# A change to a kernel

A Trainium2 kernel in Tile for eight cores. Each change is traced through the code before it is run; then its result is given, and at the end why.

## The inputs

From the reference program:

~~~python
kernel_name = 'mk_prb_d2_jaxref_r8_9c1601'
~~~

The reference program's inputs, by name, type and shape, before any split over the cores:

~~~text
L0_attn_hidden_states: bfloat16 [2, 1024, 256]
L0_attn_q_w: bfloat16 [256, 256]
L0_attn_q_b: bfloat16 [256]
L0_attn_k_w: bfloat16 [256, 256]
L0_attn_k_b: bfloat16 [256]
L0_attn_v_w: bfloat16 [256, 256]
L0_attn_v_b: bfloat16 [256]
L0_attn_o_w: bfloat16 [256, 256]
L0_attn_o_b: bfloat16 [256]
L0_ffn_W_up: bfloat16 [1024, 256]
L0_ffn_W_gate: bfloat16 [1024, 256]
L0_ffn_W_down: bfloat16 [256, 1024]
L1_attn_q_w: bfloat16 [256, 256]
L1_attn_k_w: bfloat16 [256, 256]
L1_attn_v_w: bfloat16 [256, 256]
L1_attn_q_b: bfloat16 [256]
L1_attn_k_b: bfloat16 [256]
L1_attn_v_b: bfloat16 [256]
L1_attn_out_w: bfloat16 [256, 256]
L1_attn_out_b: bfloat16 [256]
L1_ffn_SU_ug: bfloat16 [256]
L1_ffn_SU_dp: bfloat16 [1024]
L1_ffn_Wscale_ug: bfloat16 [2048]
L1_ffn_Wscale_dp: bfloat16 [256]
L1_ffn_W_up: bfloat16 [1024, 256]
L1_ffn_W_gate: bfloat16 [1024, 256]
L1_ffn_W_down: bfloat16 [256, 1024]
~~~

## The kernel

This version passes the check below.

~~~python
import ml_dtypes
import numpy as np
from concourse import mybir
import concourse.bass as bass
AF = mybir.ActivationFunctionType
OP = mybir.AluOpType
AX = mybir.AxisListType
BF = mybir.dt.bfloat16
F32 = mybir.dt.float32
ALL = ("core_a", "core_b", "hbm")
GROUPS = [list(range(8))]
def input_shard_spec():
    spec = {"L0_attn_hidden_states": ("core_a", ("core_b", "hbm"), None)}
    for n in ("L0_attn_q_w", "L0_attn_k_w", "L0_attn_v_w", "L0_attn_o_w",
              "L1_attn_q_w", "L1_attn_k_w", "L1_attn_v_w", "L1_attn_out_w",
              "L0_ffn_W_up", "L0_ffn_W_gate",
              "L1_ffn_W_up", "L1_ffn_W_gate", "L1_ffn_W_down"):
        spec[n] = (ALL, None)
    spec["L0_ffn_W_down"] = (None, ALL)
    spec["L1_ffn_Wscale_dp"] = (ALL,)
    return spec
def _hadamard(n):
    h = np.ones((1, 1), np.float32)
    while h.shape[0] < n:
        h = np.block([[h, h], [h, -h]])
    return h.astype(np.float32)
def kernel(tc, ins, outs):
    nc = tc.nc
    V, S, G, PE, SP = nc.vector, nc.scalar, nc.gpsimd, nc.tensor, nc.sync
    out = outs[0]
    of = out[:, :, :].flatten_outer_dims()
    p = np.arange(128)
    h128 = _hadamard(128)
    eye = np.eye(128, dtype=np.float32)
    blk = (p[:, None] // 16 == p[None, :] // 16).astype(np.float32)
    cst_a = nc.inline_tensor(np.concatenate([eye, -eye], 1).astype(ml_dtypes.bfloat16), name="cst_a")
    rep = ((p[:, None] % 32 == 16) & (p[:, None] // 32 == p[None, :] // 32)).astype(np.float32)
    cst_b = nc.inline_tensor(np.concatenate([blk, h128, -h128, rep], 1).astype(ml_dtypes.bfloat16), name="cst_b")
    inv = 1.0 / 10000.0 ** (np.arange(0, 16, 2, dtype=np.float32) / 16)
    ang = np.arange(1024, dtype=np.float32)[None, :] * inv[p % 8][:, None].astype(np.float32)
    sgn = np.where(p % 16 < 8, -1.0, 1.0)[:, None]
    rope = np.zeros((128, 4, 2, 256), np.float32)
    rope[:, :, 0, :] = np.cos(ang).reshape(128, 4, 256)
    rope[:, :, 1, :] = (np.sin(ang) * sgn).reshape(128, 4, 256)
    rope_d = nc.inline_tensor(rope.transpose(1, 0, 2, 3).copy(), name="rope_tab")
    ET = mybir.EngineType
    with tc.sbuf_pool(name="sb", bufs=1) as sb, \
            tc.manual_schedule(engines={ET.PE, ET.Activation, ET.DVE, ET.Pool, ET.SP}):
        def T(shape, dt, name):
            return sb.tile(shape, dt, name=name)
        def mm(o, l, r, first, last=False):
            PE.matmul(o, lhsT=l, rhs=r, start=first, stop=last, skip_group_check=True)
        def fl(ap):
            return ap.rearrange("p a b -> p (a b)")
        LQ, LK, SHIFT = 745.0, 330.0, 45.0
        gshape = {"efl": [128, 8, 6], "ekr": [128, 8, 512], "easum": [128, 8, 3], "e0": [128, 8, 8, 32], "e2u": [128, 8, 256], "e2g": [128, 8, 256],
                  "ekv": [128, 8, 34], "e2b": [128, 8, 256], "e1": [128, 12, 8, 32], "e3a": [128, 8, 512], "ek0": [128, 8, 256],
                  "ev": [128, 8, 512], "ek1": [128, 8, 256], "e3b": [128, 8, 256], "fin0": [128, 8, 256],
                  "fin1": [128, 8, 256], "fin2": [128, 8, 256]}
        gat = {n: T(sh, F32 if n in ("easum", "ekv", "efl") else BF, n) for n, sh in gshape.items()}
        cctx = tc.collective(replica_groups=GROUPS, shared_outs=[t[:] for t in gat.values()], sems=len(gat))
        cc = cctx.__enter__()
        gsem = dict(zip(gat, cc.sems))
        def bcast(n, src, pat="R p f -> S p R f", dst=None):
            dst = gat[n][:] if dst is None else dst
            cc.remote_dma_broadcast_einops(dst, src, remote_sem=gsem[n], repeat=pat)
            cc.wait_inc(gsem[n], 16, acquire=[dst])
        u0 = T([128, 3, 256], BF, "u0")
        SP.dma_start(out=u0[:, 0, :], in_=ins["L0_ffn_W_up"][:, :])
        SP.dma_start(out=u0[:, 1, :], in_=ins["L0_ffn_W_gate"][:, :])
        SP.dma_start(out=u0[:, 2, :].rearrange("p (t e) -> p t e", t=2),
                     in_=ins["L0_ffn_W_down"][:, :].rearrange("(t p) e -> p t e", p=128))
        ca = T([128, 256], BF, "ca")
        SP.dma_start(out=ca[:], in_=cst_a[:, :])
        wn0 = T([128, 256], BF, "wn0")
        x = T([128, 2, 256], BF, "x")
        SP.dma_start(out=x[:], in_=ins["L0_attn_hidden_states"][0, :, :].rearrange("(t p) d -> p t d", p=128))
        for i, n in enumerate(("q", "k", "v", "o")):
            (SP, SP, G, G)[i].dma_start(out=wn0[32 * i:32 * i + 32, :], in_=ins[f"L0_attn_{n}_w"][:, :])
        cbm = T([128, 512], BF, "cbm")
        ident, nident = ca[:, 0:128], ca[:, 128:256]
        mask, had, nhad = cbm[:, 0:128], cbm[:, 128:256], cbm[:, 256:384]
        rowb = T([128, 8, 256], BF, "rowb")
        V.memset(rowb[:], 0.0)
        rows = {}
        for i, n in enumerate(("L0_attn_k_b", "L0_attn_v_b", "L0_attn_q_b", "L0_attn_o_b", "L1_attn_k_b",
                               "L1_attn_v_b", "L1_attn_q_b", "L1_attn_out_b")):
            rows[n] = rowb[:, i, :]
        def row_dma(n):
            SP.dma_start(out=rows[n][0:1, :], in_=ins[n][:].unsqueeze(0))
        for n in ("L0_attn_k_b", "L0_attn_v_b", "L0_attn_q_b"):
            row_dma(n)
        wn1 = T([128, 256], BF, "wn1")
        for i, n in enumerate(("q", "k", "v", "out")):
            SP.dma_start(out=wn1[32 * i:32 * i + 32, :], in_=ins[f"L1_attn_{n}_w"][:, :])
        u1 = T([128, 2, 256], BF, "u1")
        brA = T([12, 128], BF, "brA")
        SP.dma_start(out=cbm[:], in_=cst_b[:, :])
        SP.dma_start(out=brA[2:4, :], in_=ins["L1_ffn_SU_ug"][:].rearrange("(t p) -> t p", t=2))
        SP.dma_start(out=brA[4:12, :], in_=ins["L1_ffn_SU_dp"][:].rearrange("(t p) -> t p", t=8))
        SP.dma_start(out=u1[:, 0, :], in_=ins["L1_ffn_W_up"][:, :])
        SP.dma_start(out=u1[:, 1, :], in_=ins["L1_ffn_W_gate"][:, :])
        for n in ("L0_attn_o_b", "L1_attn_k_b", "L1_attn_q_b", "L1_attn_v_b"):
            row_dma(n)
        pid_sp = SP.partition_id()
        cs = T([128, 2, 256], F32, "cs")
        pos = SP.snap(pid_sp % 4)
        SP.dma_start(out=cs[:].unsqueeze(0).rearrange("a p b c -> p a b c"),
                     in_=rope_d[bass.ds(pos, 1), :, :, :].rearrange("a p b c -> p a b c"))
        d1 = T([32, 1024], BF, "d1")
        SP.dma_start(out=d1[:], in_=ins["L1_ffn_W_down"][:, :])
        dsc = T([32, 1], BF, "dsc")
        SP.dma_start(out=dsc[:], in_=ins["L1_ffn_Wscale_dp"][:].unsqueeze(1))
        row_dma("L1_attn_out_b")
        wrm = T([128, 512], BF, "wrm")
        V.memset(wrm[:], 0.0)
        ones = T([128, 256], BF, "ones")
        V.memset(ones[:], 0.0)
        V.memset(ones[0:1, :], 1.0)
        rsw = T([128, 2, 256], BF, "rsw")
        V.memset(rsw[:], 0.0)
        onesf = T([128, 128], F32, "onesf")
        V.memset(onesf[:], 1.0)
        pwr = T([128, 2], F32, "pwr")
        V.memset(pwr[:], -0.5)
        epsc = T([128, 1], F32, "epsc")
        V.memset(epsc[:], 1e-6)
        shift = T([128, 1], F32, "shift")
        V.memset(shift[:], -SHIFT)
        tiny = T([128, 256], BF, "tiny")
        G.memset(tiny[:], 1e-36)
        va = T([128, 2, 2, 130], BF, "va")
        V.memset(va[:, :, :, 128:130], 1.0)
        pid_v = V.partition_id()
        b4 = V.snap((pid_v // 4) * 4)
        b41 = V.snap((pid_v // 4) * 4 + 1)
        dum = T([128, 1], F32, "dum")
        S.activation(dum[:], epsc[:], AF.Exp)
        psa = tc.psum_pool(name="psa", bufs=1)
        pa = psa.__enter__()
        nps = [0]
        def PS(bank, shape, dt, name):
            nps[0] += 1
            return pa.tile(shape, dt, name=name, tag=f"p{nps[0]}", bufs=1, offset=2048 * bank)
        def warm(n, cols=512, bank=7):
            w = PS(bank, [128, 512], F32, "w")
            for _ in range(n):
                mm(w[:, 0:cols], wrm[:, 0:128], wrm[:, 0:cols], True, True)
        asum = T([128, 3], F32, "asum")
        ajunk = T([128, 3, 256], BF, "ajunk")
        for i in range(3):
            S.activation(ajunk[:, i, :], u0[:, i, :], AF.Abs, accum_out=asum[:, i:i + 1])
        easum = gat["easum"]
        bcast("easum", asum[:])
        ln = {}
        def ln_stat(src, tag, t):
            if t == 0:
                ln[tag] = (T([128, 2, 2], F32, f"mv{tag}"), T([128, 2], F32, f"ve{tag}"), T([128, 2], F32, f"rs{tag}"))
            mv, ve, rs = ln[tag]
            st = T([128, 6], F32, f"st{tag}{t}")
            V.bn_stats(out=st[:], in_=src[t])
            V.bn_aggr(out=mv[:, t, :], in_=st[:])
            V.tensor_scalar(ve[:, t:t + 1], mv[:, t, 1:2], 1e-5, None, OP.add)
            G.tensor_tensor(rs[:, t:t + 1], ve[:, t:t + 1], pwr[:, 0:1], OP.pow)
        def ln_apply(src, tag, mid=None):
            mv, _, rs = ln[tag]
            xn = T([128, 2, 256], BF, f"xn{tag}")
            xt = T([128, 2, 256], BF, f"xt{tag}")
            pt = [PS((3, 4)[kt], [128, 2, 128], BF, f"pt{tag}{kt}") for kt in range(2)]
            for t in range(2):
                V.tensor_scalar(xn[:, t, :], src[t], mv[:, t, 0:1], rs[:, t:t + 1], OP.subtract, OP.mult)
                for kt in range(2):
                    PE.transpose(pt[kt][:, t, :], xn[:, t, 128 * kt:128 * kt + 128], ident)
                if t == 0 and mid:
                    mid()
            S.copy(xt[:, 0, :], fl(pt[0][:]))
            V.tensor_copy(xt[:, 1, :], fl(pt[1][:]))
            return xt
        xs = [x[:, t, :] for t in range(2)]
        warm(6)
        pw0 = PS(0, [128, 2, 128], BF, "pw0")
        for kt in range(2):
            PE.transpose(pw0[:, kt, :], wn0[:, 128 * kt:128 * kt + 128], ident)
        wt0 = T([128, 256], BF, "wt0")
        S.copy(wt0[:], fl(pw0[:]))
        e0 = gat["e0"]
        bcast("e0", wt0[:].rearrange("p (a c) -> p a c", c=32), "R p a c -> S p a R c")
        e0v = e0[:].rearrange("p (k m) r c -> p k m (r c)", k=2)
        ln_stat(xs, "0", 0)
        ln_stat(xs, "0", 1)
        warm(1)
        pas = PS(1, [128, 24], F32, "pas")
        mm(pas[:], onesf[:], fl(easum[:]), True, True)
        warm(5)
        tsum = T([128, 3], F32, "tsum")
        V.tensor_reduce(tsum[:], pas[:].rearrange("p (r c) -> p c r", c=3), AX.X, OP.add)
        scl = T([128, 3], F32, "scl")
        V.tensor_scalar(scl[:], tsum[:], 1.0 / 262144.0, 1e-8, OP.mult, OP.add)
        thr = T([128, 2, 3], F32, "thr")
        V.tensor_scalar(thr[:, 0, :], scl[:], 0.5, None, OP.mult)
        V.tensor_scalar(thr[:, 1, :], scl[:], -0.5, None, OP.mult)
        hs0 = thr[:, 0, 0:1]
        tq = T([128, 3, 2, 256], BF, "tq")
        wt2 = T([128, 3, 256], BF, "wt2")
        qps = {}
        def quant_a(i, bank):
            V.tensor_scalar(tq[:, i, 0, :], u0[:, i, :], thr[:, 0, i:i + 1], None, OP.is_gt)
            V.tensor_scalar(tq[:, i, 1, :], u0[:, i, :], thr[:, 1, i:i + 1], None, OP.is_lt)
            pw2 = qps[i] = PS(bank, [128, 2, 128], F32, "pw2")
            for h in range(2):
                mm(pw2[:, h, :], tq[:, i, 0, 128 * h:128 * h + 128], ident, h == 0)
                mm(pw2[:, h, :], tq[:, i, 1, 128 * h:128 * h + 128], nident, False, True)
        def quant_b(i):
            S.copy(wt2[:, i, :], fl(qps[i][:]))
            if i < 2:
                bcast(("e2u", "e2g")[i], wt2[:, i, :])
        quant_a(0, 2)
        quant_b(0)
        xt0 = ln_apply(xs, "0")
        e2 = [gat["e2u"][:].rearrange("p r (k c) -> p r k c", k=2), gat["e2g"][:].rearrange("p r (k c) -> p r k c", k=2)]
        e2b = gat["e2b"]
        h0 = T([128, 8, 256], BF, "h0")
        th = T([128, 4, 512], BF, "th")
        ta = T([128, 4, 512], BF, "ta")
        gg = T([128, 4, 512], BF, "gg")
        def ffn0_mm(i, fp, bank):
            pf = PS(bank, [128, 2, 256], F32, "pf")
            for f in range(2):
                for kt in range(2):
                    mm(pf[:, f, :], e2[i][:, 2 * fp + f, kt, :], xt0[:, kt, :], kt == 0 and f == 0, kt == 1)
            return pf
        ups = {}
        def ffn0_up(fp, bank):
            pf = ffn0_mm(0, fp, bank)
            S.activation(th[:, fp, :], fl(pf[:]), AF.Tanh, scale=hs0)
            ups[fp] = pf
        def ffn0_ta(fp):
            V.scalar_tensor_tensor(ta[:, fp, :], th[:, fp, :], 1.0, fl(ups[fp][:]), OP.add, OP.mult)
        def ffn0_gate_a(fp, bank):
            pf = ffn0_mm(1, fp, bank)
            S.activation(gg[:, fp, :], fl(pf[:]), AF.Copy, scale=cprod[:])
        def ffn0_gate_b(fp):
            V.tensor_tensor(fl(h0[:, 2 * fp:2 * fp + 2, :]), ta[:, fp, :], gg[:, fp, :], OP.mult)
        pk = [PS((1, 7)[t], [128, 256], F32, f"pk{t}") for t in range(2)]
        pv0 = PS(3, [128, 2, 256], F32, "pv0")
        mk = T([128, 2, 256], F32, "mk")
        kp = T([128, 2, 256], BF, "kp")
        for t in range(2):
            mm(pk[t][:], ones[:, 0:128], rows["L0_attn_k_b"], True)
            for kt in range(2):
                mm(pk[t][:], xt0[:, kt, 128 * t:128 * t + 128], e0v[:, kt, 1, :], False, kt == 1)
            S.activation(mk[:, t, :], pk[t][:], AF.Relu, scale=-1.0)
        quant_a(1, 5)
        quant_b(1)
        quant_a(2, 6)
        for t in range(2):
            mm(pv0[:, t, :], ones[:, 0:128], rows["L0_attn_v_b"], t == 0)
            for kt in range(2):
                mm(pv0[:, t, :], xt0[:, kt, 128 * t:128 * t + 128], e0v[:, kt, 2, :], False, kt == 1)
        for t in range(2):
            S.activation(mk[:, t, :], mk[:, t, :], AF.Exp, scale=-1.0)
            V.scalar_tensor_tensor(kp[:, t, :], pk[t][:], 0.0, mk[:, t, :], OP.max, OP.add)
        S.copy(va[:, :, :, 0:128], pv0[:].rearrange("p t (m c) -> p t m c", m=2))
        quant_b(2)
        par = T([128, 2], F32, "par")
        pm = mask.rearrange("p (a b) -> p a b", b=32)
        for e in range(2):
            V.tensor_reduce(par[:, e:e + 1], pm[:, :, 16 * e:16 * e + 1].rearrange("p a b -> p (a b)"), AX.X, OP.max)
        pid_g = G.partition_id()
        wsc = ins["L1_ffn_Wscale_ug"][:].rearrange("(a r p) -> a r p", a=2, r=8)
        G.dma_start(out=brA[0:2, :].unsqueeze(1), in_=wsc[:, bass.ds(pid_g, 1), :])
        cprod = T([128, 1], F32, "cprod")
        ffn0_up(0, 2)
        ffn0_up(1, 0)
        G.tensor_scalar(cprod[:], scl[:, 0:1], scl[:, 1:2], scl[:, 2:3], OP.mult, OP.mult)
        G.tensor_scalar(cprod[:], cprod[:], 0.5, None, OP.mult)
        pw1 = PS(3, [128, 2, 128], BF, "pw1")
        for kt in range(2):
            PE.transpose(pw1[:, kt, :], wn1[:, 128 * kt:128 * kt + 128], ident)
        wt1 = T([128, 2, 192], BF, "wt1")
        S.copy(wt1[:, :, 0:128], pw1[:])
        wsrc = pw1[:, :, 0:64].rearrange("p k (g a d) -> p k g a d", a=2, d=8)
        wsv = wt1[:, :, 128:192].rearrange("p k (g a d) -> p k g a d", a=2, d=8)
        for a in range(2):
            S.copy(wsv[:, :, :, a, :], wsrc[:, :, :, 1 - a, :])
        pc = PS(1, [128, 2, 130], F32, "pc")
        for t in range(2):
            for m in range(2):
                mm(pc[:, m, :], kp[:, t, 128 * m:128 * m + 128], va[:, t, m, :], m == 0 and t == 0, t == 1)
        kvm = T([128, 2, 128], F32, "kvm")
        V.tensor_tensor(kvm[:], pc[:, :, 0:128], mask.unsqueeze(1).to_broadcast([128, 2, 128]), OP.mult)
        kvs = T([128, 2, 17], F32, "kvs")
        V.tensor_copy(kvs[:, :, 16:17], pc[:, :, 128:129])
        V.tensor_reduce(kvs[:, :, 0:16], kvm[:].rearrange("p m (h e) -> p m e h", h=8), AX.X, OP.add)
        ekv = gat["ekv"]
        bcast("ekv", fl(kvs[:]))
        bcast("e2b", wt2[:, 2, :])
        e1 = gat["e1"]
        e1v = e1[:].rearrange("p (k m) r c -> p k m (r c)", k=2)
        bcast("e1", wt1[:].rearrange("p a (m c) -> p (a m) c", c=32), "R p a c -> S p a R c")
        ffn0_ta(0)
        warm(1, 512, 6)
        ffn0_ta(1)
        pq = PS(4, [128, 2, 256], F32, "pq")
        for m in range(2):
            mm(pq[:, m, :], rows["L0_attn_q_b"][:, 128 * m:128 * m + 128], ones[:, :], m == 0)
            for kt in range(2):
                mm(pq[:, m, :], e0v[:, kt, 0, 128 * m:128 * m + 128], xt0[:, kt, :], False, kt == 1)
        mq = T([128, 2, 256], F32, "mq")
        rq = T([128, 2, 256], F32, "rq")
        qp = T([128, 2, 256], BF, "qp")
        S.activation(mq[:], pq[:], AF.Relu, scale=-1.0)
        warm(1, 256, 6)
        ffn0_up(2, 5)
        S.activation(mq[:], mq[:], AF.Exp, scale=-1.0)
        S.activation(rq[:], pq[:], AF.Relu)
        G.tensor_tensor(fl(qp[:]), fl(rq[:]), fl(mq[:]), OP.add)
        warm(1, 512, 6)
        ffn0_ta(2)
        ffn0_up(3, 3)
        warm(1, 512, 6)
        pcb = PS(7, [128, 12], BF, "pcb")
        PE.transpose(pcb[:], brA[:], ident[0:12, 0:12])
        cb = T([128, 12], F32, "cb")
        S.copy(cb[:], pcb[:])
        su_ug, su_dp = cb[:, 2:4], cb[:, 4:12]
        du = T([128, 2, 128], BF, "du")
        for i in range(2):
            G.tensor_scalar(du[:, i, :], ident, cb[:, i:i + 1], (1.0 / 32.0, 1.0 / 16.0)[i], OP.mult, OP.mult)
        dscf = T([32, 1], F32, "dscf")
        G.tensor_scalar(dscf[:], dsc[:], 1.0 / 32.0, None, OP.mult)
        dd = T([32, 32], BF, "dd")
        G.tensor_scalar(dd[:], ident[0:32, 0:32], dscf[:], None, OP.mult)
        for i, n in enumerate(("L1_attn_k_b", "L1_attn_q_b")):
            for a in range(2):
                G.tensor_copy(rsw[0:1, i, :].rearrange("p (g a d) -> p g a d", a=2, d=8)[:, :, a, :],
                              rows[n][0:1, :].rearrange("p (g a d) -> p g a d", a=2, d=8)[:, :, 1 - a, :])
        ffn0_gate_a(0, 2)
        ffn0_gate_a(1, 0)
        ffn0_gate_a(2, 5)
        y0 = [PS((6, 7)[t], [128, 256], F32, f"y0{t}") for t in range(2)]
        for t in range(2):
            mm(y0[t][:], ones[:, 0:128], rows["L0_attn_o_b"], True)
            mm(y0[t][:], ident, x[:, t, :], False)
        def ffn0_down(fs, ts=(0, 1)):
            for f in fs:
                for t in ts:
                    mm(y0[t][:], h0[:, f, 128 * t:128 * t + 128], e2b[:, f, :], False, f == 7)
        kvt = T([128, 34], F32, "kvt")
        V.tensor_reduce(kvt[:], ekv[:, bass.ds(b4, 4), :].rearrange("p r f -> p f r"), AX.X, OP.add)
        kbd = T([128, 2, 8, 17], BF, "kbd")
        V.tensor_tensor(kbd[:], mask.rearrange("p (h e) -> p h e", h=8)[:, :, 0].unsqueeze(1).unsqueeze(3).to_broadcast([128, 2, 8, 17]),
                        kvt[:].rearrange("p (m f) -> p m f", m=2).unsqueeze(2).to_broadcast([128, 2, 8, 17]), OP.mult)
        ffn0_ta(3)
        ffn0_gate_b(0)
        an = T([128, 2, 256], BF, "an")
        rz0 = T([128, 2, 16], F32, "rz0")
        pn = []
        for t in range(2):
            pn.append(PS((1, 4)[t], [128, 16, 17], F32, f"pn{t}"))
            for m in range(2):
                mm(pn[t][:, 8 * m:8 * m + 8, :], qp[:, m, 128 * t:128 * t + 128], kbd[:, m, :, :], m == 0, True)
        ffn0_gate_a(3, 3)
        for t in range(2):
            V.tensor_scalar(rz0[:, t, :], pn[t][:, :, 16], 1e-6, None, OP.add)
        ffn0_gate_b(1)
        for t in range(2):
            V.reciprocal(rz0[:, t, :], rz0[:, t, :])
        for t in range(2):
            V.tensor_tensor(an[:, t, :].rearrange("p (h e) -> p h e", h=16), pn[t][:, :, 0:16],
                            rz0[:, t, :].unsqueeze(2).to_broadcast([128, 16, 16]), OP.mult)
        ffn0_down(range(2))
        pu1 = PS(0, [128, 4, 128], F32, "pu1")
        for i in range(2):
            for kt in range(2):
                mm(pu1[:, 2 * i + kt, :], u1[:, i, 128 * kt:128 * kt + 128], du[:, i, :], i == 0 and kt == 0, True)
        ut = T([128, 4, 128], BF, "ut")
        S.copy(ut[:], pu1[:])
        utv = ut[:].rearrange("p (i k) c -> p i k c", i=2)
        ffn0_down(range(2, 4))
        pat = PS(1, [128, 2, 256], BF, "pat")
        for t in range(2):
            for m in range(2):
                PE.transpose(pat[:, m, 128 * t:128 * t + 128], an[:, t, 128 * m:128 * m + 128], ident)
        ffn0_gate_b(2)
        ffn0_gate_b(3)
        at0 = T([128, 2, 256], BF, "at0")
        V.tensor_copy(at0[:], pat[:])
        ffn0_down(range(4, 6))
        for t in range(2):
            ffn0_down(range(6, 8), (t,))
            for m in range(2):
                mm(y0[t][:], at0[:, m, 128 * t:128 * t + 128], e0v[:, m, 3, :], False, m == 1)
        pd1 = PS(5, [128, 8, 32], F32, "pd1")
        for t in range(8):
            mm(pd1[:, t, :], d1[:, 128 * t:128 * t + 128], dd[:], t == 0, True)
        dt_ = T([128, 256], BF, "dt_")
        S.copy(dt_[:], fl(pd1[:]))
        ph1 = PS(2, [128, 2, 2, 128], F32, "ph1")
        for k2 in range(2):
            for kt in range(2):
                mm(ph1[:, :, k2, :], nhad if (k2 == 1 and kt == 1) else had, utv[:, :, kt, :], k2 == 0 and kt == 0, kt == 1)
        wt3 = T([128, 2, 2, 128], BF, "wt3")
        for k2 in range(2):
            S.activation(wt3[:, :, k2, :], ph1[:, :, k2, :], AF.Copy, scale=su_ug[:, k2:k2 + 1])
        e3a = gat["e3a"]
        e3av = e3a[:].rearrange("p r (i k c) -> p r i k c", i=2, k=2)
        ys = [y0[t][:] for t in range(2)]
        ln_stat(ys, "1", 0)
        ln_stat(ys, "1", 1)
        bcast("e3a", wt3[:].rearrange("p a b c -> p (a b c)"))
        vb = T([128, 8, 16, 32], BF, "vb")
        G.memset(vb[:, :, :, 16:32], 0.0)
        G.memset(vb[:, :, :, 16:17], 1.0)
        warm(2, 512, 0)
        wa = T([128, 256], F32, "wa")
        def down_first():
            warm(1, 512, 0)
            ph2 = PS(0, [128, 256], F32, "ph2")
            mm(ph2[:], had, dt_[:], True, True)
            S.copy(wa[:], ph2[:])
            proj_b(pq0, 0, "L1_attn_q_b", 0)
        x1 = T([128, 2, 256], F32, "x1")
        def half(pp, j):
            return pp[j][:] if isinstance(pp, list) else pp[:, j, :]
        def proj_b(pp, mi, n, m):
            bs = (rows[n], rsw[:, 1 - mi, :])
            for j in range(2):
                mm(half(pp, j), bs[j][:, 128 * m:128 * m + 128], ones[:, :], j == 0 or isinstance(pp, list))
        def proj(pp, mi, m):
            for j, mm_ in enumerate((mi, mi + 4)):
                for kt in range(2):
                    mm(half(pp, j), e1v[:, kt, mm_, 128 * m:128 * m + 128], xt1[:, kt, :], False, kt == 1)
        pk0 = [PS((5, 1)[j], [128, 256], F32, f"pk0{j}") for j in range(2)]
        pq0 = PS(2, [128, 2, 256], F32, "pq0")
        proj_b(pk0, 1, "L1_attn_k_b", 0)
        xt1 = ln_apply(ys, "1", down_first)
        kT = T([128, 2, 256], BF, "kT")
        qT = T([128, 2, 256], BF, "qT")
        ek = [gat["ek0"], gat["ek1"]]
        ev = gat["ev"]
        def rope_a(pp):
            ra = sb.tile([128, 2, 256], F32, name="ra", tag="ra", bufs=2)
            V.tensor_tensor(ra[:], pp[:], cs[:], OP.mult)
            return ra
        def ropes(dst, pp, m):
            ra = sb.tile([128, 2, 256], F32, name="ra", tag="ra", bufs=2)
            if isinstance(pp, list):
                for j in range(2):
                    V.tensor_tensor(ra[:, j, :], pp[j][:], cs[:, j, :], OP.mult)
            else:
                V.tensor_tensor(ra[:], pp[:], cs[:], OP.mult)
            V.tensor_tensor(dst[:, m, :], ra[:, 0, :], ra[:, 1, :], OP.add)
        sq = T([128, 2, 2, 256], BF, "sq")
        kg = T([128, 2, 256], BF, "kg")
        pair = []
        def norms(m, i, bank):
            if m == 0:
                n2 = PS(bank, [128, 256], F32, "n2")[:]
            else:
                if i == 0:
                    pair.append(PS(bank, [128, 2, 256], F32, "n2"))
                n2 = pair[0][:, i, :]
            mm(n2, mask, sq[:, m, i, :], m == 0 or i == 0, True)
            return n2
        def kgate(m, bank):
            n2 = norms(m, 0, bank)
            V.scalar_tensor_tensor(kg[:, m, :], n2, LK, kT[:, m, :], OP.is_le, OP.mult)
            return n2
        qm = T([128, 2, 2, 2, 128], BF, "qm")
        plim = T([128, 2], F32, "plim")
        for e in range(2):
            G.tensor_scalar(plim[:, e:e + 1], par[:, e:e + 1], LQ + 1.0, -1.0, OP.mult, OP.add)
        def qsquare(m):
            V.tensor_tensor(sq[:, m, 1, :], qT[:, m, :], qT[:, m, :], OP.mult)
        def qmask(m, n2):
            for e in range(2):
                V.scalar_tensor_tensor(qm[:, m, :, e, :], n2.rearrange("p (t c) -> p t c", t=2), plim[:, e:e + 1],
                                       qT[:, m, :].rearrange("p (t c) -> p t c", t=2), OP.is_le, OP.mult)
        for t in range(2):
            mm(y0[t][:], ones[:, 0:128], rows["L1_attn_out_b"], False)
        proj(pk0, 1, 0)
        ropes(kT, pk0, 0)
        S.activation(sq[:, 0, 0, :], pk0[0][:], AF.Square)
        proj(pq0, 0, 0)
        S.activation(sq[:, 0, 1, :], pq0[:, 0, :], AF.Square)
        kgate(0, 3)
        bcast("ek0", kg[:, 0, :])
        pv = PS(1, [128, 2, 256], F32, "pv")
        for t in range(2):
            mm(pv[:, t, :], ones[:, 0:128], rows["L1_attn_v_b"], t == 0)
            for kt in range(2):
                mm(pv[:, t, :], xt1[:, kt, 128 * t:128 * t + 128], e1v[:, kt, 2, :], False, kt == 1)
        vn = T([128, 2, 256], BF, "vn")
        n2q = norms(0, 1, 4)
        S.copy(vn[:], pv[:])
        for t in range(2):
            S.copy(x1[:, t, :], y0[t][:])
        bcast("ev", fl(vn[:]))
        wt4 = T([128, 8, 32], BF, "wt4")
        def down_second():
            wb = T([128, 256], F32, "wb")
            src, dst = wa, wb
            for g in (1, 2, 4):
                sv = src[:].rearrange("p (a b c) -> p a b c", b=2, c=32 * g)
                dv = dst[:].rearrange("p (a b c) -> p a b c", b=2, c=32 * g)
                G.tensor_tensor(dv[:, :, 0, :], sv[:, :, 0, :], sv[:, :, 1, :], OP.add)
                G.tensor_tensor(dv[:, :, 1, :], sv[:, :, 0, :], sv[:, :, 1, :], OP.subtract)
                src, dst = dst, src
            G.tensor_tensor(wt4[:], src[:].rearrange("p (t c) -> p t c", t=8),
                            su_dp.unsqueeze(2).to_broadcast([128, 8, 32]), OP.mult)
        down_second()
        pk1 = PS(0, [128, 2, 256], F32, "pk1")
        proj_b(pk1, 1, "L1_attn_k_b", 1)
        proj(pk1, 1, 1)
        ropes(qT, pq0, 0)
        qmask(0, n2q)
        rk1 = rope_a(pk1)
        h1 = T([128, 8, 256], BF, "h1")
        th1 = T([128, 8, 256], BF, "th1")
        gt1 = T([128, 8, 256], BF, "gt1")
        pgs = {}
        def ffn1_gate(h, bank):
            pf = PS(bank, [128, 2, 256], F32, "pg")
            for f in range(2):
                for kt in range(2):
                    mm(pf[:, f, :], e3av[:, 2 * h + f, 1, kt, :], xt1[:, kt, :], kt == 0 and f == 0, kt == 1)
            S.activation(fl(th1[:, 2 * h:2 * h + 2, :]), fl(pf[:]), AF.Tanh, scale=0.5)
            pgs[h] = pf
        def ffn1_silu(h):
            V.scalar_tensor_tensor(fl(gt1[:, 2 * h:2 * h + 2, :]), fl(th1[:, 2 * h:2 * h + 2, :]), 1.0, fl(pgs[h][:]), OP.add, OP.mult)
        kb = [(T([128, 1, 2, 128], BF, f"kba{m}"), T([128, 3, 2, 128], BF, f"kbb{m}")) for m in range(2)]
        def kcopy(m):
            V.tensor_copy(kb[m][0][:].rearrange("p r t c -> p r (t c)"), ek[m][:, bass.ds(b4, 1), :])
            V.tensor_copy(kb[m][1][:].rearrange("p r t c -> p r (t c)"), ek[m][:, bass.ds(b41, 3), :])
        def vcopy():
            for t in range(2):
                V.tensor_copy(vb[:].rearrange("p (r t) h c -> p r t h c", t=2)[:, :, t, :, 0:16],
                              ev[:, bass.ds(b4, 4), 256 * t:256 * t + 256].rearrange("p r (h c) -> p r h c", h=16))
        for g in (1, 2, 3, 0):
            ffn1_gate(g, 4 + g)
        kcopy(0)
        for g in (1, 2, 3, 0):
            ffn1_silu(g)
        y1 = None
        pus = [None] * 4
        def ffn1_up(u):
            f, kt = u // 2, u % 2
            h = f // 2
            if u % 4 == 0:
                pus[h] = PS((7, 6)[h % 2], [128, 2, 256], F32, "pu")
            mm(pus[h][:, f % 2, :], e3av[:, f, 0, kt, :], xt1[:, kt, :], u % 4 == 0, kt == 1)
            if u % 4 == 3:
                V.tensor_tensor(h1[:, 2 * h:2 * h + 2, :], gt1[:, 2 * h:2 * h + 2, :], pus[h][:], OP.mult)
        e3b = gat["e3b"]
        e3bv = e3b[:].rearrange("p r (t c) -> p r t c", t=8)
        def ffn1_down(i):
            nonlocal y1
            if i == 0:
                y1 = PS(6, [128, 2, 256], F32, "y1")
            t, f = 1 - i // 8, i % 8
            mm(y1[:, t, :], h1[:, f, 128 * t:128 * t + 128], e3bv[:, :, f, :], i == 0)
        pq1 = [None]
        def q1(j):
            if j == 0:
                pq1[0] = PS(5, [128, 2, 256], F32, "pq1")
            bs = (rows["L1_attn_q_b"], rsw[:, 1, :])
            mm(pq1[0][:, j, :], bs[j][:, 128:256], ones[:, :], j == 0)
            for kt in range(2):
                mm(pq1[0][:, j, :], e1v[:, kt, 4 * j, 128:256], xt1[:, kt, :], False, kt == 1)
            if j == 1:
                ropes(qT, pq1[0], 1)
                qsquare(1)
        gat_e = gat["efl"]
        flg = T([128, 1], mybir.dt.int32, "flg")
        safe = T([128, 1], F32, "safe")
        mx = T([128, 6], F32, "mx")
        fmx = T([128, 4], F32, "fmx")
        limt = T([128, 2, 2], F32, "limt")
        G.memset(limt[:, :, 0], LK)
        G.memset(limt[:, :, 1], LQ)
        bad = T([128, 5], BF, "bad")
        G.memset(bad[:], 0.0)
        kbar = T([128, 2], F32, "kbar")
        kbm = T([128, 2, 8], BF, "kbm")
        mn = T([8, 1], F32, "mn")
        cnt = T([128, 1], F32, "cnt")
        wop = T([128, 4, 256], BF, "wop")
        G.memset(wop[:], 0.0)
        wopv = wop[:].rearrange("p (m j) e -> p m j e", m=2)
        for jp in range(2):
            for c in range(4):
                h16 = 16 * (4 * jp + c)
                SP.dma_start(out=wopv[32 * c:32 * c + 16, :, jp, :], in_=e1v[h16:h16 + 16, :, 3, :])
        all1 = T([128, 128], BF, "all1")
        G.memset(all1[:], 1.0)
        hm = T([128, 8], F32, "hm")
        G.tensor_copy(hm[:], mask.rearrange("p (h e) -> p h e", h=8)[:, :, 0])
        def peak():
            n2 = PS(6, [128, 2, 256], F32, "n2p")
            mm(fl(n2[:]), mask, fl(sq[:, 0, :, :]), True, True)
            n2k.append(n2)
        def spread():
            V.tensor_reduce(mx[:, 4:6], kT[:], AX.X, OP.add)
            bcast("efl", mx[:])
            bcast("ekr", fl(kT[:]))
        def flags_a():
            V.tensor_reduce(fmx[:], gat_e[:, :, 0:4].rearrange("p r c -> p c r"), AX.X, OP.max)
            V.tensor_tensor(bad[:, 0:4], fmx[:], fl(limt[:]), OP.is_gt)
            V.tensor_reduce(kbar[:], gat_e[:, bass.ds(b4, 4), 4:6].rearrange("p r c -> p c r"), AX.X, OP.add)
            V.tensor_tensor(kbm[:], hm[:].unsqueeze(1).to_broadcast([128, 2, 8]),
                            kbar[:].unsqueeze(2).to_broadcast([128, 2, 8]), OP.mult)
        def flags_b():
            pm = PS(6, [8, 2, 256], F32, "pm")
            for m in range(2):
                mm(pm[:, m, :], kbm[:, m, :], qT[:, m, :], m == 0, True)
            V.tensor_reduce(mn[:], fl(pm[:]), AX.X, OP.min)
            V.tensor_scalar(bad[0:8, 4:5], mn[:], (SHIFT - 79.0) * 4.0 * 1024.0, None, OP.is_lt)
        def flags_c():
            pb = PS(5, [128, 5], F32, "pb")
            mm(pb[:], all1[:], bad[:], True, True)
            V.tensor_reduce(cnt[:], pb[:], AX.X, OP.add)
            V.tensor_scalar(safe[:], cnt[:], 0.5, None, OP.is_lt)
            V.tensor_scalar(flg[:], cnt[:], 0.5, None, OP.is_gt)
        reg = None
        def exact_flag():
            nonlocal reg
            reg = nc.values_load(flg[0:1, 0:1], min_val=0, max_val=1,
                                 skip_runtime_bounds_check_because="a flag, 0 or 1")
        def exact():
            with tc.If(reg > 0):
                kbu = T([128, 2, 1024], BF, "kbu")
                ekr = gat["ekr"][:].rearrange("p r (m c) -> p r m c", m=2)
                for m in range(2):
                    V.tensor_copy(kbu[:, m, :].rearrange("p (r c) -> p r c", r=4), ekr[:, bass.ds(b4, 4), m, :])
                oall = T([128, 32, 16], BF, "oall")
                with tc.For_i(0, 32) as i:
                    exact_head(kbu, oall, i)
                pt = PS(7, [128, 2, 256], BF, "ptx")
                for b in range(4):
                    PE.transpose(pt[:, b // 2, 128 * (b % 2):128 * (b % 2) + 128], fl(oall[:, 8 * b:8 * b + 8, :]), ident)
                ats = T([128, 2, 256], BF, "ats")
                V.tensor_copy(ats[:], pt[:])
                for t in range(2):
                    for m in range(2):
                        mm(y1[:, t, :], ats[:, m, 128 * t:128 * t + 128], e1v[:, m, 3, :], False)
        def exact_head(kbu, oall, i):
            h, mt, m = i % 8, i // 8, i // 16
            qh = sb.tile([128, 128], BF, name="qh", tag="qh")
            V.tensor_scalar(qh[:], fl(qT[:])[:, bass.ds(mt * 128, 128)], hm[:, bass.ds(h, 1)], None, OP.mult)
            ps = PS(0, [128, 1024], F32, "sx")
            for j in range(2):
                mm(ps[:, 512 * j:512 * j + 512], qh[:], kbu[:, bass.ds(m, 1), 512 * j:512 * j + 512].rearrange("p a c -> p (a c)"), True, True)
            nm = sb.tile([128, 2], F32, name="nm", tag="nm")
            V.tensor_reduce(nm[:, 0:1], ps[:], AX.X, OP.max)
            V.tensor_scalar(nm[:, 1:2], nm[:, 0:1], -0.25, None, OP.mult)
            px = sb.tile([128, 1024], BF, name="px", tag="px")
            S.activation(px[:], ps[:], AF.Exp, scale=0.25, bias=nm[:, 1:2])
            pt = PS(2, [128, 8, 128], BF, "ptp")
            for b in range(8):
                PE.transpose(pt[:, b, :], px[:, 128 * b:128 * b + 128], ident)
            pts = sb.tile([128, 8, 128], BF, name="pts", tag="pts")
            V.tensor_copy(pts[:], pt[:])
            o = PS(3, [128, 32], F32, "ox")
            for b in range(8):
                mm(o[:], pts[:, b, :], vb[:, b, bass.ds(h + m * 8, 1), :].rearrange("p a c -> p (a c)"), b == 0, b == 7)
            rz = sb.tile([128, 1], F32, name="rzx", tag="rzx")
            V.reciprocal(rz[:], o[:, 16:17])
            V.tensor_scalar(oall[:, bass.ds(i, 1), :], o[:, 0:16].unsqueeze(1), rz[:], None, OP.mult)
        tiles = ((0, 128), (128, 64), (192, 64))
        chunks = [(ti, m, jp, kc) for ti, m in ((0, 0), (1, 0), (1, 1), (0, 1), (2, 0), (2, 1))
                  for jp in range(2) for kc in range((4, 2, 2)[ti])]
        prs = [None] * 32
        po, ost = {}, {}
        onek = T([128, 32], BF, "onek")
        G.memset(onek[:], 1.0)
        def scores(ci):
            ti, m, jp, kc = chunks[ci]
            q0, qw = tiles[ti]
            nk = 256 // qw
            s = PS(2 * (ci % 2), [128, 2, nk, 2 * qw], F32, "s")
            for kk in range(nk):
                b = kc * nk + kk
                for j in range(2):
                    r0 = 32 * (2 * jp + j)
                    mm(s[:, j, kk, :], kb[m][min(b // 2, 1)][r0:r0 + 32, max(b // 2 - 1, 0), b % 2, :],
                       qm[r0:r0 + 32, m, q0 // 128, :, q0 % 128:q0 % 128 + qw], kk == 0, True)
            prs[ci] = sb.tile([128, 2, nk, 2, qw], BF, name="pr", tag="pr", bufs=7)
            S.activation(prs[ci][:].rearrange("p a b c d -> p (a b c d)"),
                         s[:].rearrange("p a b c -> p (a b c)"), AF.Exp, scale=0.25, bias=-SHIFT)
        def values(ci):
            ti, m, jp, kc = chunks[ci]
            qw = tiles[ti][1]
            nk = 256 // qw
            if ti < 2:
                if jp == 0 and kc == 0:
                    po[ti, m] = PS(4 if ti == m else 5, [128, 2, qw], F32, "po")
                o, z = po[ti, m][:, jp, :], None
            else:
                if kc == 0 and (m == 1 or jp == 0):
                    po[ti, m, jp] = PS((4, 4, 5, 7)[2 * m + jp], [128, 2, 2 - m, qw], F32, "po2")
                t = po[ti, m, 0 if m == 0 else jp]
                o, z = t[:, 0, jp * (1 - m), :], t[:, 1, jp * (1 - m), :]
            fresh = ti < 2 and kc == 0 and jp == 0
            if ti == 2 and kc == 0 and (jp == 0 or m == 1):
                n = 2 * (2 - m) * qw
                mm(t[:].rearrange("p a b c -> p (a b c)"), ones[:, 0:128], tiny[:, 0:n], True)
            for kk in range(nk):
                b = kc * nk + kk
                last = b == 7
                for j in range(2):
                    for e in range(2):
                        c = 2 * j + e
                        mm(o[32 * c:32 * c + 32, :], vb[:, b, 8 * m + 4 * jp + c, :], prs[ci][:, j, kk, e, :],
                           fresh and kk == 0, last)
                if z is not None and m == 1:
                    for j in range(2):
                        for e in range(2):
                            c = 2 * j + e
                            mm(z[32 * c:32 * c + 32, :], onek[:], prs[ci][:, j, kk, e, :], False, last)
        def norm_a(ti, m):
            o = T([128, 2, tiles[ti][1]], BF, f"oT{ti}{m}")
            V.tensor_copy(o[:], po[ti, m][:])
            ost[ti, m] = o
        def norm_b(ti, m):
            qw = tiles[ti][1]
            pt = PS(7, [qw, 2, 4, 32], BF, "pto")
            for g in range(2):
                PE.transpose(pt[:, g, :, :].rearrange("p a b -> p (a b)"), ost[ti, m][:, g, :], ident)
            rz = T([qw, 2, 4], F32, f"rz{ti}{m}")
            V.tensor_scalar(rz[:], pt[:, :, :, 16], 1e-36, None, OP.max)
            V.reciprocal(rz[:], rz[:])
            on = T([qw, 2, 4, 16], BF, f"on{ti}{m}")
            V.scalar_tensor_tensor(on[:], pt[:, :, :, 0:16], safe[0:qw, :], rz[:].unsqueeze(3).to_broadcast([qw, 2, 4, 16]),
                                   OP.mult, OP.mult)
            ost[ti, m] = on
        def norm_c(ti, m):
            qw = tiles[ti][1]
            pt = PS(7, [128, qw], BF, "ptc")
            PE.transpose(pt[:], ost[ti, m][:].rearrange("p a b c -> p (a b c)"), ident[0:qw, 0:qw])
            ot = T([128, qw], BF, f"ot{ti}{m}")
            V.tensor_copy(ot[:], pt[:])
            ost[ti, m] = ot
        def yrows(ti):
            q0, qw = tiles[ti]
            return slice(q0 % 128, q0 % 128 + qw), q0 // 128
        def norm_d(ti, m):
            r, t = yrows(ti)
            mm(y1[r, t, :], ost[ti, m][:], e1v[:, m, 3, :], False, m == 1)
        def z_copy(jp):
            ob = T([128, 64], BF, f"ob{jp}")
            V.tensor_copy(ob[:], po[2, 0, 0][:, 0, jp, :])
            ost[2, 0, jp] = ob
        def z_spread(jp):
            mm(po[2, 0, 0][:, 1, jp, :], cbm[:, 384:512], ost[2, 0, jp][:], False)
        def norm_z(m, jp):
            t, i = (po[2, 0, 0], jp) if m == 0 else (po[2, 1, jp], 0)
            rz = T([128, 64], F32, f"rzz{m}{jp}")
            V.reciprocal(rz[:], t[:, 1, i, :])
            at = T([128, 64], BF, f"at{m}{jp}")
            V.scalar_tensor_tensor(at[:], t[:, 0, i, :], safe[:], rz[:], OP.mult, OP.mult)
            ost[2, m, jp] = at
        def norm_y(m, jp):
            r, t = yrows(2)
            mm(y1[r, t, :], ost[2, m, jp][:], wop[:, 2 * m + jp, :], False, m == 1 and jp == 1)
        def store(ti):
            r, t = yrows(ti)
            qw = tiles[ti][1]
            res = T([128, 256], BF, f"res{ti}")
            V.tensor_tensor(res[r, :], y1[r, t, :], x1[r, t, :], OP.add)
            f = gat[f"fin{ti}"]
            bcast(f"fin{ti}", res[r, :], dst=f[r, :, :])
            SP.dma_start(out=of.rearrange("(r t p) d -> t p r d", t=256 // qw, p=qw)[tiles[ti][0] // qw], in_=f[r, :, :])
        side = {i: [] for i in range(34)}
        def kadd():
            V.tensor_tensor(kT[:, 1, :], rk1[:, 0, :], rk1[:, 1, :], OP.add)
            V.tensor_tensor(sq[:, 1, 0, :], kT[:, 1, :], kT[:, 1, :], OP.mult)
        side[1].append(kadd)
        n2k = []
        def k1():
            n2k.append(kgate(1, 7))
            bcast("ek1", kg[:, 1, :])
            bcast("e3b", fl(wt4[:]))
        def q1m():
            n2 = norms(1, 1, 7)
            qmask(1, n2)
            V.tensor_reduce(mx[:, 2:3], n2k[1], AX.X, OP.max)
            V.tensor_reduce(mx[:, 3:4], n2, AX.X, OP.max)
            V.tensor_reduce(mx[:, 0:2], n2k[0][:], AX.X, OP.max)
            spread()
            kcopy(1)
        side[1].append(lambda: q1(0))
        side[3].append(k1)
        side[5].append(q1m)
        side[2].append(lambda: q1(1))
        for u in range(16):
            side[(7, 7, 7, 9, 9, 9, 11, 11, 11, 13, 13, 15, 15, 15, 17, 17)[u]].append(lambda u=u: ffn1_up(u))
        for i in range(16):
            side[(19, 19, 19, 21, 21, 21, 23, 23, 23, 25, 25, 27, 27, 27, 29, 29)[i]].append(lambda i=i: ffn1_down(i))
        for ti, m, slots in ((0, 0, (10, 16, 17)), (1, 0, (14, 18, 19)), (1, 1, (18, 20, 21)), (0, 1, (26, 27, 28))):
            for slot, fn in zip(slots, (norm_a, norm_b, norm_c)):
                side[slot].append(lambda fn=fn, ti=ti, m=m: fn(ti, m))
        side[3].insert(0, peak)
        side[11].append(flags_a)
        side[13].insert(0, flags_b)
        side[15].insert(0, flags_c)
        side[16].append(exact_flag)
        side[21].insert(0, exact)
        side[25] += [lambda: norm_d(1, 0), lambda: norm_d(1, 1), lambda: store(1)]
        side[29] += [lambda: norm_d(0, 0), lambda: norm_d(0, 1), lambda: store(0)]
        side[28].append(lambda: z_copy(0))
        side[29] += [lambda: z_spread(0), lambda: norm_z(0, 0)]
        side[30].append(lambda: z_copy(1))
        done = 0
        for ci in range(32):
            scores(ci)
            if ci == 1:
                vcopy()
            if (ci % 2 == 0 and ci >= 4) or ci == 31:
                while done < (31 if ci == 31 else ci - 1):
                    values(done)
                    if done == 29:
                        z_spread(1)
                        norm_z(0, 1)
                        norm_z(1, 0)
                    done += 1
            if ci in (20, 23):
                warm(1, 256, 4)
            if ci in (0, 2, 5):
                warm((2, 0, 1, 1, 1, 1)[ci], (384, 384, 384, 0, 0, 256)[ci], (3, 6, 6, 6, 6, 5)[ci])
            for fn in side[ci]:
                fn()
        values(31)
        norm_y(0, 0)
        norm_y(0, 1)
        norm_y(1, 0)
        norm_z(1, 1)
        norm_y(1, 1)
        store(2)
        psa.__exit__(None, None, None)
        cctx.__exit__(None, None, None)
~~~

## The check

Each version is built for the chip and then run in the instruction-level simulator with its race detector on. The run must end, and the outputs must be finite and agree with the reference within bounds. A version can fail by a data race, a semaphore race, a deadlock, NaN or inf, wrong values, a read of memory that it has not written, or a refusal by the build. The simulator fills memory that was never written with NaN and refuses most reads of bytes that still belong to an earlier tile. Tile gives a tile its slot at its first write; tiles of one tag take their slots in the order in which the code first writes them, while other ready work may be reordered; a deadlock over slots is found when the kernel is built. The race detector takes semaphore waits and drains, with what follows from them, as order. Queue order serves between TensorE's matmuls and transposes, except in the row-tile case below; on another engine it does not order a compute instruction's write after an earlier compute instruction's read, whatever the distance. It also counts as data races, when nothing orders them, two engines on one PSUM bank and 32-partition quadrant, reads included; two matmuls from different row tiles of one tiling mode into one bank and quadrant; and two Pool instructions in which different Q7 cores both read or both write the same 16 partitions, the cores being counted from each operand's start partition. A wait on an engine's compute instruction covers its earlier compute instructions. Most reads of SBUF or PSUM bytes last written under another tensor's name are refused, padding included.

## Change 1, to the kernel above

~~~diff
--- before.py
+++ after.py
@@ -585,13 +585,12 @@
         kbm = T([128, 2, 8], BF, "kbm")
         mn = T([8, 1], F32, "mn")
         cnt = T([128, 1], F32, "cnt")
-        wop = T([128, 4, 256], BF, "wop")
+        wop = T([128, 2, 256], BF, "wop")
         G.memset(wop[:], 0.0)
-        wopv = wop[:].rearrange("p (m j) e -> p m j e", m=2)
         for jp in range(2):
             for c in range(4):
                 h16 = 16 * (4 * jp + c)
-                SP.dma_start(out=wopv[32 * c:32 * c + 16, :, jp, :], in_=e1v[h16:h16 + 16, :, 3, :])
+                SP.dma_start(out=wop[32 * c:32 * c + 16, jp, :], in_=e1v[h16:h16 + 16, 1, 3, :])
         all1 = T([128, 128], BF, "all1")
         G.memset(all1[:], 1.0)
         hm = T([128, 8], F32, "hm")
@@ -617,7 +616,7 @@
             V.tensor_reduce(mn[:], fl(pm[:]), AX.X, OP.min)
             V.tensor_scalar(bad[0:8, 4:5], mn[:], (SHIFT - 79.0) * 4.0 * 1024.0, None, OP.is_lt)
         def flags_c():
-            pb = PS(5, [128, 5], F32, "pb")
+            pb = PS(4, [128, 5], F32, "pb")
             mm(pb[:], all1[:], bad[:], True, True)
             V.tensor_reduce(cnt[:], pb[:], AX.X, OP.add)
             V.tensor_scalar(safe[:], cnt[:], 0.5, None, OP.is_lt)
@@ -667,9 +666,9 @@
             rz = sb.tile([128, 1], F32, name="rzx", tag="rzx")
             V.reciprocal(rz[:], o[:, 16:17])
             V.tensor_scalar(oall[:, bass.ds(i, 1), :], o[:, 0:16].unsqueeze(1), rz[:], None, OP.mult)
-        tiles = ((0, 128), (128, 64), (192, 64))
-        chunks = [(ti, m, jp, kc) for ti, m in ((0, 0), (1, 0), (1, 1), (0, 1), (2, 0), (2, 1))
-                  for jp in range(2) for kc in range((4, 2, 2)[ti])]
+        tiles = ((0, 128), (128, 128), (128, 64), (192, 64))
+        chunks = [(ti, m, jp, kc) for ti, m in ((0, 0), (1, 0), (0, 1), (2, 1), (3, 1))
+                  for jp in range(2) for kc in range(4 if ti < 2 else 2)]
         prs = [None] * 32
         po, ost = {}, {}
         onek = T([128, 32], BF, "onek")
@@ -688,23 +687,24 @@
             prs[ci] = sb.tile([128, 2, nk, 2, qw], BF, name="pr", tag="pr", bufs=7)
             S.activation(prs[ci][:].rearrange("p a b c d -> p (a b c d)"),
                          s[:].rearrange("p a b c -> p (a b c)"), AF.Exp, scale=0.25, bias=-SHIFT)
+        def last_tile(ti, jp):
+            t = po[ti, 0 if ti == 2 else jp]
+            i = jp if ti == 2 else 0
+            return t[:, 0, i, :], t[:, 1, i, :]
         def values(ci):
             ti, m, jp, kc = chunks[ci]
             qw = tiles[ti][1]
             nk = 256 // qw
             if ti < 2:
                 if jp == 0 and kc == 0:
-                    po[ti, m] = PS(4 if ti == m else 5, [128, 2, qw], F32, "po")
+                    po[ti, m] = PS(4 if ti == 0 else 5, [128, 2, qw], F32, "po")
                 o, z = po[ti, m][:, jp, :], None
             else:
-                if kc == 0 and (m == 1 or jp == 0):
-                    po[ti, m, jp] = PS((4, 4, 5, 7)[2 * m + jp], [128, 2, 2 - m, qw], F32, "po2")
-                t = po[ti, m, 0 if m == 0 else jp]
-                o, z = t[:, 0, jp * (1 - m), :], t[:, 1, jp * (1 - m), :]
+                if kc == 0 and (ti == 3 or jp == 0):
+                    t = po[ti, jp] = PS(5 if ti == 2 else (4, 7)[jp], [128, 2, 4 - ti, qw], F32, "po2")
+                    mm(t[:].rearrange("p a b c -> p (a b c)"), ones[:, 0:128], tiny[:, 0:2 * (4 - ti) * qw], True)
+                o, z = last_tile(ti, jp)
             fresh = ti < 2 and kc == 0 and jp == 0
-            if ti == 2 and kc == 0 and (jp == 0 or m == 1):
-                n = 2 * (2 - m) * qw
-                mm(t[:].rearrange("p a b c -> p (a b c)"), ones[:, 0:128], tiny[:, 0:n], True)
             for kk in range(nk):
                 b = kc * nk + kk
                 last = b == 7
@@ -713,7 +713,7 @@
                         c = 2 * j + e
                         mm(o[32 * c:32 * c + 32, :], vb[:, b, 8 * m + 4 * jp + c, :], prs[ci][:, j, kk, e, :],
                            fresh and kk == 0, last)
-                if z is not None and m == 1:
+                if ti == 3 and jp == 1:
                     for j in range(2):
                         for e in range(2):
                             c = 2 * j + e
@@ -747,29 +747,31 @@
         def norm_d(ti, m):
             r, t = yrows(ti)
             mm(y1[r, t, :], ost[ti, m][:], e1v[:, m, 3, :], False, m == 1)
-        def z_copy(jp):
-            ob = T([128, 64], BF, f"ob{jp}")
-            V.tensor_copy(ob[:], po[2, 0, 0][:, 0, jp, :])
-            ost[2, 0, jp] = ob
-        def z_spread(jp):
-            mm(po[2, 0, 0][:, 1, jp, :], cbm[:, 384:512], ost[2, 0, jp][:], False)
-        def norm_z(m, jp):
-            t, i = (po[2, 0, 0], jp) if m == 0 else (po[2, 1, jp], 0)
-            rz = T([128, 64], F32, f"rzz{m}{jp}")
-            V.reciprocal(rz[:], t[:, 1, i, :])
-            at = T([128, 64], BF, f"at{m}{jp}")
-            V.scalar_tensor_tensor(at[:], t[:, 0, i, :], safe[:], rz[:], OP.mult, OP.mult)
-            ost[2, m, jp] = at
-        def norm_y(m, jp):
-            r, t = yrows(2)
-            mm(y1[r, t, :], ost[2, m, jp][:], wop[:, 2 * m + jp, :], False, m == 1 and jp == 1)
+        def z_copy(ti, jp):
+            ob = T([128, 64], BF, f"ob{ti}{jp}")
+            V.tensor_copy(ob[:], last_tile(ti, jp)[0])
+            ost[ti, 1, jp] = ob
+        def z_spread(ti, jp):
+            mm(last_tile(ti, jp)[1], cbm[:, 384:512], ost[ti, 1, jp][:], False)
+        rzz = {}
+        def norm_r(ti, jp):
+            rz = rzz[ti, jp] = T([128, 64], F32, f"rzz{ti}{jp}")
+            V.reciprocal(rz[:], last_tile(ti, jp)[1])
+        def norm_at(ti, jp):
+            at = T([128, 64], BF, f"at{ti}{jp}")
+            V.scalar_tensor_tensor(at[:], last_tile(ti, jp)[0], safe[:], rzz[ti, jp][:], OP.mult, OP.mult)
+            ost[ti, 1, jp] = at
+        def norm_y(ti, jp):
+            r, t = yrows(ti)
+            mm(y1[r, t, :], ost[ti, 1, jp][:], wop[:, jp, :], False, jp == 1)
         def store(ti):
             r, t = yrows(ti)
             qw = tiles[ti][1]
             res = T([128, 256], BF, f"res{ti}")
             V.tensor_tensor(res[r, :], y1[r, t, :], x1[r, t, :], OP.add)
-            f = gat[f"fin{ti}"]
-            bcast(f"fin{ti}", res[r, :], dst=f[r, :, :])
+            n = f"fin{max(0, ti - 1)}"
+            f = gat[n]
+            bcast(n, res[r, :], dst=f[r, :, :])
             SP.dma_start(out=of.rearrange("(r t p) d -> t p r d", t=256 // qw, p=qw)[tiles[ti][0] // qw], in_=f[r, :, :])
         side = {i: [] for i in range(34)}
         def kadd():
@@ -797,7 +799,7 @@
             side[(7, 7, 7, 9, 9, 9, 11, 11, 11, 13, 13, 15, 15, 15, 17, 17)[u]].append(lambda u=u: ffn1_up(u))
         for i in range(16):
             side[(19, 19, 19, 21, 21, 21, 23, 23, 23, 25, 25, 27, 27, 27, 29, 29)[i]].append(lambda i=i: ffn1_down(i))
-        for ti, m, slots in ((0, 0, (10, 16, 17)), (1, 0, (14, 18, 19)), (1, 1, (18, 20, 21)), (0, 1, (26, 27, 28))):
+        for ti, m, slots in ((0, 0, (10, 16, 17)), (1, 0, (18, 19, 20)), (0, 1, (26, 27, 28))):
             for slot, fn in zip(slots, (norm_a, norm_b, norm_c)):
                 side[slot].append(lambda fn=fn, ti=ti, m=m: fn(ti, m))
         side[3].insert(0, peak)
@@ -806,11 +808,10 @@
         side[15].insert(0, flags_c)
         side[16].append(exact_flag)
         side[21].insert(0, exact)
-        side[25] += [lambda: norm_d(1, 0), lambda: norm_d(1, 1), lambda: store(1)]
+        side[25].append(lambda: norm_d(1, 0))
         side[29] += [lambda: norm_d(0, 0), lambda: norm_d(0, 1), lambda: store(0)]
-        side[28].append(lambda: z_copy(0))
-        side[29] += [lambda: z_spread(0), lambda: norm_z(0, 0)]
-        side[30].append(lambda: z_copy(1))
+        side[28].append(lambda: z_copy(2, 0))
+        side[29] += [lambda: z_spread(2, 0), lambda: norm_r(2, 0), lambda: norm_at(2, 0)]
         done = 0
         for ci in range(32):
             scores(ci)
@@ -819,23 +820,31 @@
             if (ci % 2 == 0 and ci >= 4) or ci == 31:
                 while done < (31 if ci == 31 else ci - 1):
                     values(done)
+                    if done == 27:
+                        z_copy(2, 1)
                     if done == 29:
-                        z_spread(1)
-                        norm_z(0, 1)
-                        norm_z(1, 0)
+                        z_spread(2, 1)
+                        z_copy(3, 0)
+                        norm_r(2, 1)
+                        norm_at(2, 1)
                     done += 1
             if ci in (20, 23):
-                warm(1, 256, 4)
+                warm(1, 256, 5)
             if ci in (0, 2, 5):
                 warm((2, 0, 1, 1, 1, 1)[ci], (384, 384, 384, 0, 0, 256)[ci], (3, 6, 6, 6, 6, 5)[ci])
             for fn in side[ci]:
                 fn()
+        z_spread(3, 0)
+        norm_r(3, 0)
+        norm_y(2, 0)
+        norm_y(2, 1)
+        store(2)
+        norm_at(3, 0)
         values(31)
-        norm_y(0, 0)
-        norm_y(0, 1)
-        norm_y(1, 0)
-        norm_z(1, 1)
-        norm_y(1, 1)
-        store(2)
+        norm_r(3, 1)
+        norm_y(3, 0)
+        norm_at(3, 1)
+        norm_y(3, 1)
+        store(3)
         psa.__exit__(None, None, None)
         cctx.__exit__(None, None, None)
~~~

### Trace

1. The diff, hunk by hunk.
 - `wop` shrinks to [128, 2, 256]; eight DMAs fill it from `e1v[.., 1, 3, :]`.
 - `flags_c` puts `pb` in bank 4 (was 5).
 - `tiles` has four entries; `chunks` is re-ordered.
 - `last_tile` is new; `values` changes banks (4 for ti 0, 5 for ti 1 and 2, 4 and 7 for ti 3) and seeds inside the else branch.
 - The direct `onek` sum remains only for ti == 3, jp == 1.
 - `z_copy`, `z_spread`, `norm_r`, `norm_at` and `norm_y` take (ti, jp).
 - `store` maps tiles 0, 2, 3 to `fin0`, `fin1`, `fin2`.
 - Side slots, `warm` banks (5) and the tail change.

2. Chunk count. (0,0) gives 2·4 = 8 (ci 0-7), (1,0) gives 8 (8-15), (0,1) gives 8 (16-23), (2,1) gives 4 (24-27), (3,1) gives 4 (28-31). The total is 32, which matches `prs = [None] * 32`. Rows 0-127 receive m 0 and 1; rows 128-255 receive m 0 through tile 1 and m 1 through tiles 2 and 3. Each pair of row and m is covered once.

3. Issue times of `values`. ci=4 gives 0-2, ci=6 gives 3,4, ci=10 gives 7,8, ci=18 gives 15,16, ci=26 gives 23,24, ci=28 gives 25,26, ci=30 gives 27,28, ci=31 gives 29,30, and 31 comes in the tail. Are the results complete before the reads? `norm_a(0,0)` in slot 10 follows values(7). `norm_a(1,0)` in slot 18 follows values(15). `norm_a(0,1)` in slot 26 follows values(23). All three read complete sums.

4. Bank 4, in order: `pg` for h=0 (read by `ffn1_silu(0)` before the loop), po[0,0] (ci 4 to slot 10), `pb` (slot 15, read at once by `V.tensor_reduce`), po[0,1] (ci 18 to slot 26), po[3,0] (values(28), ci 30, to `norm_at(3,0)`). No lifetime overlaps another.

5. Bank 5: `pq1` (slots 1-2), `warm` at ci 5, po[1,0] (ci 10 to slot 18), `warm` at ci 20 and 23, po[2,0] (values(24), ci 26, to `norm_at(2,1)` at ci 31). The old `pb` in bank 5 at slot 15 would have fallen inside po[1,0]; the new line has bank 4. The old bank-4 warms would have fallen inside po[0,1]; they now name bank 5. Both moves fit.

6. Bank 7: `pus` for h=2 ends at u=11 in slot 15. Then `norm_b`/`norm_c` for (0,0) at 16, 17 and for (1,0) at 19, 20, `ptx` of `exact` at 21, (0,1) at 27, 28, and po[3,1] at values(30), ci 31. Is `ptx` inside another life? `norm_c(1,0)` has already copied its tile in slot 20, so it is not.

7. Shapes for tile 1 with qw=128. `scores` takes nk=2 and `s` is [128,2,2,256] fp32, 2 KiB per j, so the two row tiles of j=0 and j=1 write different banks. `qm[.., 1, :, 0:128]` is in bounds. `norm_b` has `rz` [128,2,4] and `ident`; `norm_c` uses `ident[0:128,0:128]`. `norm_d(1,0)` writes y1[0:128, 1, :].

8. Accumulate bits in y1. `ffn1_down(0)` starts on y1[:,1,:] with start true and clears the whole bank; by the Trainium skill's PSUM page later flagless matmuls overwrite clear columns and add to set ones. t=1 has i 0-7, all issued by slot 23, and `norm_d(1,0)` in slot 25 adds. `norm_y(2,·)` adds to rows 0-63 and `norm_y(3,·)` to rows 64-127. No later start touches bank 6.

9. Seeds. For ti=2, kc=0, jp=0: `t` is [128,2,2,64], 256 columns, and `tiny[:, 0:256]` fits exactly. For ti=3: [128,2,1,64], 128 columns, at values(28) and values(30). One M=128 matmul with start sets all four quadrants, and later `values` and `z_spread` matmuls pass False. For ti=1, `fresh` is true only at jp=0, kc=0, kk=0, one start per quadrant c; jp=1 columns find clear bits and overwrite first.

10. Which denominators are written? For (2,0), values(24) and (25) finish at ci 28; `z_copy(2,0)` is in slot 28, and spread, reciprocal and product follow in slot 29. For (2,1), values(27) precedes `z_copy(2,1)`, with the spread after values(29). For (3,0), values(29) precedes `z_copy(3,0)`, and `z_spread(3,0)` is in the tail before `norm_r(3,0)`. For (3,1), `onek` adds over chunks 30 and 31 and `norm_r(3,1)` follows values(31). Does the `rep` matrix fit m=1? Row 32c+16 holds the ones column of `vb` for any head, and `rep` spreads it to its 32 rows. It does.

11. Does an `ost` key get overwritten too soon? For (2,0), (2,1) and (3,0), `ost[ti,1,jp]` is first `ob`, consumed by `z_spread`, then `at`. In the tail `z_spread(3,0)` precedes `norm_at(3,0)`, and `norm_y(3,0)` comes after it. `norm_y(2,0)` and `norm_y(2,1)` find `at20` and `at21`. The 3-tuples do not meet the 2-tuples.

12. `wop`. Destination [16,256], source `e1v[h16:h16+16, 1, 3, :]` [16,256], with h16 = 16(4jp+c), the head placed at rows 32c. The memset covers the remaining rows, so the denominator row is multiplied by zero. The only reader is `norm_y`, with m=1 throughout; m=0 now goes through `e1v[:, 0, 3, :]` in `norm_d`.

13. `store`. Tile 2: r = 0:64, t=1, t-count 4, index 128//64 = 2, `fin1`. Tile 3: r = 64:128, index 3, `fin2`. Tile 0: index 0 of 2, `fin0`. Each name, and so each semaphore in `gsem`, is used once and waited for once. All eight cores issue in the same order. Output rows 0-127, 128-191 and 192-255 of every shard are covered.

14. Engines meeting in PSUM. V reads y1[0:64,1,:] in `store(2)` before PE writes y1[64:128] in `norm_y(3,0)`; these are different quadrants, and Tile orders same-bank pairs inside one tensor in any case. The V read by `z_copy(2,0)` against PE writes of jp=1 in bank 5 is one tensor too. `norm_at` has one PSUM tensor input (`rz` and `safe` are in SBUF), so it keeps the one-PSUM-input rule.

15. Slots and the exact branch. At most five `pr` tiles are pending (ci 4) against bufs=7; each is 1024 elements for either qw. `exact` still finds y1 allocated at slot 19, and `safe` = 0 zeroes `norm_b` and `norm_at` alike. SBUF falls, as `wop` loses 1 KiB.

16. Precision. The m=1 denominators of tile 2 and half of tile 3 pass through bf16 once, at most about 2^-8 relative, comparable with the bf16 rounding of `at`. The m=0 part of rows 128-191 keeps its path.

17. Weighing. No fault was met. The riskiest new access is po[2,0] in bank 5, close to po[1,0] and the warms; `norm_a(1,0)` in slot 18 and the last warm at ci 23 both precede values(24) at ci 26. The forecast is a pass.

Verdict before the run: it passes the check (chance of passing: 90 in 100).

### Result

The version passed the check.

## Why change 1 passed

A near version deadlocked:

~~~text
concourse.bass_interp.DeadlockException: Deadlock detected!
Tile w_1111 (needed by I-1112, InstMatmult from kernel.py::52) is waiting for a slot of tag 'p94' of pool 'psa' (bufs=1); live tiles on the bytes of that tag's free slots: po_1058.
If tiles on the same bytes must be live at the same time, give one of them other bytes, for example with offset= or a larger ring window.
Core 0, ins I-1114, InstMatmult from kernel.py::740 deadlocked waiting for instruction I-1112, InstMatmult from kernel.py::52 to start in instruction I-1114
Core 0, ins I-1116, InstTensorCopy from kernel.py::742 deadlocked waiting for instruction I-1114, InstMatmult from kernel.py::740 to complete in instruction I-1116
[cut]
~~~

From that version to this one:

~~~diff
--- before.py
+++ after.py
@@ -830,5 +830,5 @@
                     done += 1
             if ci in (20, 23):
-                warm(1, 256, 4)
+                warm(1, 256, 5)
             if ci in (0, 2, 5):
                 warm((2, 0, 1, 1, 1, 1)[ci], (384, 384, 384, 0, 0, 256)[ci], (3, 6, 6, 6, 6, 5)[ci])
~~~

The likeliest break was a PSUM slot held by a live accumulator when a later tile on the same bytes needs it. The new order puts m=1 of tile 0 third, so `po[ti, m] = PS(4 if ti == 0 else 5, ...)` opens `po[0, 1]` in bank 4 at values(16), issued at ci 18. It stays live until `norm_a(0, 1)` in slot 26.

The near version kept `warm(1, 256, 4)` at ci 20 and 23. At ci 20 the warm tile, `w_1111`, asks for bank 4, and the message names `po_1058` as live there; by the schedule this is likely `po[0, 1]`. Its release needs matmuls that stand later in the TensorE queue than the warm (values(17) and values(18) are issued at ci 20 before the warm; values(19), at ci 22, is the next), so the queue blocks itself. The matmul and `InstTensorCopy` listed behind it are likely `norm_c(1, 0)` of slot 20.

`warm(1, 256, 5)` avoids this: `po[1, 0]` in bank 5 was last read by `norm_a(1, 0)` in slot 18, and `po[2, 0]` opens there only at values(24), ci 26. `pb` in bank 4 at slot 15 lies likewise between `norm_a(0, 0)` in slot 10 and ci 18.

The deciding rule comes from the message and the check's text: a tile cannot take bytes of a live tile, and a cycle over slots is a deadlock.

On a chip. No chip run of this version is shown, and a pass in the simulator leaves that open.

The trace in hindsight. The forecast was right. Step 5 decided it: it said the old bank-4 warms would fall inside `po[0, 1]`, which is the fault the near version shows, and steps 4 and 6 did the same lifetime count for banks 4 and 7. The recount agrees: values(16) at ci 18, slot 26 for the last read, values(24) at ci 26, five pending `pr` tiles against `bufs=7`. The pass settles, for the simulator, the open doubts on slots, on the seeds of step 9 and on the bf16 denominators of step 16, for the input tried. Whether the `exact` branch ran is not shown.

To carry over. When a change reorders accumulation groups over fixed PSUM banks, list each bank's tiles from first write to last read, warm-up matmuls included, and check that none is first written while another is live and its release waits on later instructions of the same queue.
